# Attention layer: the evacuation of the value accumulator (`encode`) moves from the Vector engine to the Scalar engine

A Trainium2 kernel in raw Bass, reviewed for correctness before it was run.

## The reference

~~~python
import numpy as np
import jax
import jax.numpy as jnp
def _softmax(x, axis=-1):
    return jax.nn.softmax(x, axis=axis)
def _gelu(x):
    return jax.nn.gelu(x, approximate=True)
def _silu(x):
    return jax.nn.silu(x)
def _sigmoid(x):
    return jax.nn.sigmoid(x)
def _layernorm(x, axis=-1, eps=1e-05):
    m = jnp.mean(x, axis=axis, keepdims=True)
    v = jnp.var(x, axis=axis, keepdims=True)
    return (x - m) / jnp.sqrt(v + eps)
def _scatter_add(tgt, idx, src, axis=0):
    return tgt.at[idx].add(src)
def _segment_sum(src, seg, n):
    return jax.ops.segment_sum(src, seg, n)
kernel_name = 'mk_hybrid_d1_jaxref_r8_468520'
def setup_inputs(seed: int=0):
    np.random.seed(seed)
    _w = jnp.asarray
    def _L0_attn_a_setup():
        import jax, jax.numpy as jnp
        import numpy as np
        EPS = 1e-05
        CHUNK = 128
        def lightning_attn(q, k, v, ld, chunk=CHUNK):
            b, n, h, d = q.shape
            nc = n // chunk
            idx = jnp.arange(chunk)
            diff = idx[:, None] - idx[None, :]
            mask = diff >= 0
            D = jnp.exp(ld[:, None, None] * jnp.where(mask, diff, 0)) * mask
            q_decay = jnp.exp(ld[None, :] * (idx + 1)[:, None])
            k_decay = jnp.exp(ld[None, :] * (chunk - 1 - idx)[:, None])
            chunk_decay = jnp.exp(ld * chunk)
            qc = jnp.moveaxis(q.reshape(b, nc, chunk, h, d), 1, 0)
            kc = jnp.moveaxis(k.reshape(b, nc, chunk, h, d), 1, 0)
            vc = jnp.moveaxis(v.reshape(b, nc, chunk, h, d), 1, 0)
            def step(S, inp):
                qb, kb, vb = inp
                scores = jnp.einsum('bchd,bshd->bhcs', qb, kb) * D[None]
                o_intra = jnp.einsum('bhcs,bshd->bchd', scores, vb)
                o_inter = jnp.einsum('bchd,bhde->bche', qb, S) * q_decay[None, :, :, None]
                S_new = chunk_decay[None, :, None, None] * S + jnp.einsum('bshd,bshe->bhde', kb * k_decay[None, :, :, None], vb)
                return (S_new, o_intra + o_inter)
            S0 = jnp.zeros((b, h, d, d), dtype=q.dtype)
            S_final, oc = jax.lax.scan(step, S0, (qc, kc, vc))
            out = jnp.moveaxis(oc, 0, 1).reshape(b, n, h, d)
            return (out, S_final)
        def group_rmsnorm_fused_gate(o, gate, w, num_heads):
            b, n, d = o.shape
            hd = d // num_heads
            o = o * jax.nn.sigmoid(gate)
            og = o.reshape(b, n, num_heads, hd)
            og = og * jax.lax.rsqrt(jnp.mean(og * og, axis=-1, keepdims=True) + EPS)
            return og.reshape(b, n, d) * w
        key = jax.random.key(seed)
        ks = jax.random.split(key, 10)
        B, N, D, H = (2, 512, 256, 16)
        HD = D // H
        s = 1.0 / np.sqrt(D)
        x = jax.random.normal(ks[0], (B, N, D), dtype=jnp.float32)
        log_decay = -jax.random.uniform(ks[1], (H,), dtype=jnp.float32, minval=0.01, maxval=1.0)
        Wq = jax.random.normal(ks[2], (D, D), dtype=jnp.float32) * s
        Wk = jax.random.normal(ks[3], (D, D), dtype=jnp.float32) * s
        Wv = jax.random.normal(ks[4], (D, D), dtype=jnp.float32) * s
        Wo = jax.random.normal(ks[5], (D, D), dtype=jnp.float32) * s
        Wg1 = jax.random.normal(ks[6], (D, HD), dtype=jnp.float32) * s
        Wg2 = jax.random.normal(ks[7], (HD, D), dtype=jnp.float32) / np.sqrt(HD)
        norm_w = jnp.ones((D,), dtype=jnp.float32)
        return {'x': x, 'log_decay': log_decay, 'Wq': Wq, 'Wk': Wk, 'Wv': Wv, 'Wo': Wo, 'Wg1': Wg1, 'Wg2': Wg2, 'norm_w': norm_w}
    _L0_attn_a_in = _L0_attn_a_setup()
    def _L0_attn_b_setup():
        import jax, jax.numpy as jnp
        import numpy as np
        B, T, C = (4, 256, 256)
        N, K = (16, 4)
        G, H = (N // K, C // N)
        def _rmsnorm(x):
            var = jnp.mean(jnp.square(x.astype(jnp.float32)), axis=-1, keepdims=True)
            return (x * jax.lax.rsqrt(var + 1e-06)).astype(x.dtype)
        def _sine_table(features, length, max_timescale=10000.0):
            fraction = jnp.arange(0, features, 2, dtype=jnp.float32) / features
            timescale = max_timescale ** fraction
            sinusoid = jnp.einsum('i,j->ij', jnp.arange(length).astype(jnp.float32), 1.0 / timescale, precision=jax.lax.Precision.HIGHEST)
            sinusoid = jnp.concatenate([sinusoid, sinusoid], axis=-1)
            return (jnp.sin(sinusoid), jnp.cos(sinusoid))
        def _rotate_half(x):
            x1, x2 = jnp.split(x, 2, axis=-1)
            return jnp.concatenate([-x2, x1], axis=-1)
        key = jax.random.key(seed)
        kx, kq, kk, kv, ko = jax.random.split(key, 5)
        q_std = float(np.sqrt(2.0 / (5.0 * C)))
        o_std = 2.0 / 24 / float(np.sqrt(N * H))
        return {'x': jax.random.normal(kx, (B, T, C), dtype=jnp.float32), 'Wq': jax.random.normal(kq, (C, N * H), dtype=jnp.float32) * q_std, 'Wk': jax.random.normal(kk, (C, K * H), dtype=jnp.float32) * q_std, 'Wv': jax.random.normal(kv, (C, K * H), dtype=jnp.float32) * q_std, 'Wout': jax.random.normal(ko, (N * H, C), dtype=jnp.float32) * o_std}
    _L0_attn_b_in = _L0_attn_b_setup()
    def _L0_ffn_setup():
        import jax, jax.numpy as jnp
        import numpy as np
        NUM_EXPERTS = 32
        TOP_K = 8
        THRESHOLD = 0.8
        HIDDEN = 256
        INTER = 96
        key = jax.random.key(seed)
        k1, k2, k3, k4 = jax.random.split(key, 4)
        hidden_states = jax.random.normal(k1, (2, 128, HIDDEN), jnp.float32)
        gate_weight = jax.random.normal(k2, (NUM_EXPERTS, HIDDEN), jnp.float32) * 0.02
        gate_up_proj = jax.random.normal(k3, (NUM_EXPERTS, 2 * INTER, HIDDEN), jnp.float32) * 0.02
        down_proj = jax.random.normal(k4, (NUM_EXPERTS, HIDDEN, INTER), jnp.float32) * 0.02
        return {'hidden_states': hidden_states, 'gate_weight': gate_weight, 'gate_up_proj': gate_up_proj, 'down_proj': down_proj}
    _L0_ffn_in = _L0_ffn_setup()
    _d = {'L0_attn_a_x': _L0_attn_a_in['x'], 'L0_attn_a_log_decay': _L0_attn_a_in['log_decay'], 'L0_attn_a_Wq': _L0_attn_a_in['Wq'], 'L0_attn_a_Wk': _L0_attn_a_in['Wk'], 'L0_attn_a_Wv': _L0_attn_a_in['Wv'], 'L0_attn_a_Wo': _L0_attn_a_in['Wo'], 'L0_attn_a_Wg1': _L0_attn_a_in['Wg1'], 'L0_attn_a_Wg2': _L0_attn_a_in['Wg2'], 'L0_attn_a_norm_w': _L0_attn_a_in['norm_w'], 'L0_attn_b_Wq': _L0_attn_b_in['Wq'], 'L0_attn_b_Wk': _L0_attn_b_in['Wk'], 'L0_attn_b_Wv': _L0_attn_b_in['Wv'], 'L0_attn_b_Wout': _L0_attn_b_in['Wout'], 'L0_ffn_gate_weight': _L0_ffn_in['gate_weight'], 'L0_ffn_gate_up_proj': _L0_ffn_in['gate_up_proj'], 'L0_ffn_down_proj': _L0_ffn_in['down_proj']}
    _x0 = _d['L0_attn_a_x']
    _d['L0_attn_a_x'] = jax.random.normal(jax.random.fold_in(jax.random.key(seed), 1), (4, 512, 256), dtype=_x0.dtype)
    del _x0
    return _d
def reference(L0_attn_a_x, L0_attn_a_log_decay, L0_attn_a_Wq, L0_attn_a_Wk, L0_attn_a_Wv, L0_attn_a_Wo, L0_attn_a_Wg1, L0_attn_a_Wg2, L0_attn_a_norm_w, L0_attn_b_Wq, L0_attn_b_Wk, L0_attn_b_Wv, L0_attn_b_Wout, L0_ffn_gate_weight, L0_ffn_gate_up_proj, L0_ffn_down_proj):
    def _L0_attn_a_ref(x, log_decay, Wq, Wk, Wv, Wo, Wg1, Wg2, norm_w):
        import jax, jax.numpy as jnp
        import numpy as np
        EPS = 1e-05
        CHUNK = 128
        def lightning_attn(q, k, v, ld, chunk=CHUNK):
            b, n, h, d = q.shape
            nc = n // chunk
            idx = jnp.arange(chunk)
            diff = idx[:, None] - idx[None, :]
            mask = diff >= 0
            D = jnp.exp(ld[:, None, None] * jnp.where(mask, diff, 0)) * mask
            q_decay = jnp.exp(ld[None, :] * (idx + 1)[:, None])
            k_decay = jnp.exp(ld[None, :] * (chunk - 1 - idx)[:, None])
            chunk_decay = jnp.exp(ld * chunk)
            qc = jnp.moveaxis(q.reshape(b, nc, chunk, h, d), 1, 0)
            kc = jnp.moveaxis(k.reshape(b, nc, chunk, h, d), 1, 0)
            vc = jnp.moveaxis(v.reshape(b, nc, chunk, h, d), 1, 0)
            def step(S, inp):
                qb, kb, vb = inp
                scores = jnp.einsum('bchd,bshd->bhcs', qb, kb) * D[None]
                o_intra = jnp.einsum('bhcs,bshd->bchd', scores, vb)
                o_inter = jnp.einsum('bchd,bhde->bche', qb, S) * q_decay[None, :, :, None]
                S_new = chunk_decay[None, :, None, None] * S + jnp.einsum('bshd,bshe->bhde', kb * k_decay[None, :, :, None], vb)
                return (S_new, o_intra + o_inter)
            S0 = jnp.zeros((b, h, d, d), dtype=q.dtype)
            S_final, oc = jax.lax.scan(step, S0, (qc, kc, vc))
            out = jnp.moveaxis(oc, 0, 1).reshape(b, n, h, d)
            return (out, S_final)
        def group_rmsnorm_fused_gate(o, gate, w, num_heads):
            b, n, d = o.shape
            hd = d // num_heads
            o = o * jax.nn.sigmoid(gate)
            og = o.reshape(b, n, num_heads, hd)
            og = og * jax.lax.rsqrt(jnp.mean(og * og, axis=-1, keepdims=True) + EPS)
            return og.reshape(b, n, d) * w
        b, n, d = x.shape
        H = log_decay.shape[0]
        hd = d // H
        q = jax.nn.silu(jnp.einsum('bnd,de->bne', x, Wq).reshape(b, n, H, hd))
        k = jax.nn.silu(jnp.einsum('bnd,de->bne', x, Wk).reshape(b, n, H, hd))
        v = jax.nn.silu(jnp.einsum('bnd,de->bne', x, Wv).reshape(b, n, H, hd))
        o, _ = lightning_attn(q, k, v, log_decay)
        o = o.reshape(b, n, d)
        gate = jnp.einsum('bnk,kd->bnd', jnp.einsum('bnd,dk->bnk', x, Wg1), Wg2)
        o = group_rmsnorm_fused_gate(o, gate, norm_w, H)
        return jnp.einsum('bnd,de->bne', o, Wo)
    def _L0_attn_b_ref(x, Wq, Wk, Wv, Wout):
        import jax, jax.numpy as jnp
        import numpy as np
        B, T, C = (4, 256, 256)
        N, K = (16, 4)
        G, H = (N // K, C // N)
        def _rmsnorm(x):
            var = jnp.mean(jnp.square(x.astype(jnp.float32)), axis=-1, keepdims=True)
            return (x * jax.lax.rsqrt(var + 1e-06)).astype(x.dtype)
        def _sine_table(features, length, max_timescale=10000.0):
            fraction = jnp.arange(0, features, 2, dtype=jnp.float32) / features
            timescale = max_timescale ** fraction
            sinusoid = jnp.einsum('i,j->ij', jnp.arange(length).astype(jnp.float32), 1.0 / timescale, precision=jax.lax.Precision.HIGHEST)
            sinusoid = jnp.concatenate([sinusoid, sinusoid], axis=-1)
            return (jnp.sin(sinusoid), jnp.cos(sinusoid))
        def _rotate_half(x):
            x1, x2 = jnp.split(x, 2, axis=-1)
            return jnp.concatenate([-x2, x1], axis=-1)
        b, t, c = x.shape
        q = _rmsnorm(x @ Wq)
        k = _rmsnorm(x @ Wk)
        v = x @ Wv
        q = q.reshape(b, t, K, G, H)
        k = k.reshape(b, t, K, H)
        v = v.reshape(b, t, K, H)
        sin, cos = _sine_table(H, t)
        qcos, qsin = (cos[None, :, None, None, :], sin[None, :, None, None, :])
        kcos, ksin = (cos[None, :, None, :], sin[None, :, None, :])
        q = (q * qcos + _rotate_half(q) * qsin).astype(q.dtype)
        k = (k * kcos + _rotate_half(k) * ksin).astype(k.dtype)
        scale = jax.lax.rsqrt(jnp.array(H, dtype=jnp.float32)).astype(q.dtype)
        q = q * scale
        logits = jnp.einsum('btkgh,bskh->bkgts', q, k)
        probs = jax.nn.softmax(logits.astype(jnp.float32), axis=-1).astype(logits.dtype)
        enc = jnp.einsum('bkgts,bskh->btkgh', probs, v)
        return enc.reshape(b, t, N * H) @ Wout
    def _L0_ffn_ref(hidden_states, gate_weight, gate_up_proj, down_proj):
        import jax, jax.numpy as jnp
        import numpy as np
        NUM_EXPERTS = 32
        TOP_K = 8
        THRESHOLD = 0.8
        HIDDEN = 256
        INTER = 96
        B, S, H = hidden_states.shape
        x = hidden_states.reshape(-1, H)
        logits = x @ gate_weight.T
        probs = jax.nn.softmax(logits.astype(jnp.float32), axis=-1).astype(logits.dtype)
        top_vals, top_idx = jax.lax.top_k(probs, TOP_K)
        renorm = top_vals / jnp.clip(jnp.sum(top_vals, axis=-1, keepdims=True), 1e-12)
        cum = jnp.cumsum(renorm, axis=-1)
        num_keep = jnp.minimum(jnp.sum((cum < THRESHOLD).astype(jnp.int32), axis=-1) + 1, TOP_K)
        active = jnp.arange(TOP_K)[None, :] < num_keep[:, None]
        rw = top_vals * active.astype(top_vals.dtype)
        rw = rw / jnp.clip(jnp.sum(rw, axis=-1, keepdims=True), 1e-12)
        combine = jnp.sum(jax.nn.one_hot(top_idx, NUM_EXPERTS, dtype=rw.dtype) * rw[..., None], axis=1)
        def body(acc, params):
            w_gu, w_d, ce = params
            gu = x @ w_gu.T
            g, u = jnp.split(gu, 2, axis=-1)
            h = jax.nn.silu(g) * u
            return (acc + h @ w_d.T * ce[:, None], None)
        out, _ = jax.lax.scan(body, jnp.zeros_like(x), (gate_up_proj, down_proj, combine.T))
        return out.reshape(B, S, H)
    x = L0_attn_a_x
    x = x + _L0_attn_a_ref(_layernorm(x, axis=-1), L0_attn_a_log_decay, L0_attn_a_Wq, L0_attn_a_Wk, L0_attn_a_Wv, L0_attn_a_Wo, L0_attn_a_Wg1, L0_attn_a_Wg2, L0_attn_a_norm_w)
    x = x + _L0_ffn_ref(_layernorm(x, axis=-1), L0_ffn_gate_weight, L0_ffn_gate_up_proj, L0_ffn_down_proj)
    x = x + _L0_attn_b_ref(_layernorm(x, axis=-1), L0_attn_b_Wq, L0_attn_b_Wk, L0_attn_b_Wv, L0_attn_b_Wout)
    x = x + _L0_ffn_ref(_layernorm(x, axis=-1), L0_ffn_gate_weight, L0_ffn_gate_up_proj, L0_ffn_down_proj)
    return x
_drawn_inputs = setup_inputs
def setup_inputs(seed=0):
    import zlib
    import numpy as np
    out = dict(_drawn_inputs(seed))
    spreads = {'L0_attn_a_norm_w': (1.0, 0.2)}
    factors = {'L0_attn_b_Wq': 8.0,
     'L0_attn_b_Wk': 8.0,
     'L0_attn_b_Wv': 4.704,
     'L0_attn_b_Wout': 4.678,
     'L0_ffn_gate_weight': 8.0,
     'L0_ffn_gate_up_proj': 8.0,
     'L0_ffn_down_proj': 8.0}
    for name, (base, spread) in spreads.items():
        noise = np.random.default_rng([zlib.crc32(name.encode()), seed]).standard_normal(out[name].shape)
        drawn = base * np.exp(spread * noise) if base else spread * noise
        out[name] = jnp.asarray(drawn.astype(out[name].dtype))
    for name, factor in factors.items():
        out[name] = (out[name] * factor).astype(out[name].dtype)
    return out
~~~

## The kernel before

This version passed the check below.

Parts that the change does not touch are left out, as marked.

~~~python
from contextlib import ExitStack, contextmanager
import concourse.bass as bass
import numpy as np
from concourse import mybir
F32 = mybir.dt.float32
F32R = mybir.dt.float32r
I32 = mybir.dt.int32
U32 = mybir.dt.uint32
ALU = mybir.AluOpType
ACT = mybir.ActivationFunctionType
AX = mybir.AxisListType
P = 128
B, N, D = 4, 512, 256
TT = N // P
NT = B * TT
KD = D // P
H, HD = 16, 16
KV = 4
G = H // KV
PAD = 32
E, TOPK, KEEP = 32, 8, 0.8
RANKS = TOPK - 1
assert (TOPK - 1) / TOPK > KEEP
INTER = 96
QKV = D + 2 * KV * HD
ROW = D + 2 * E
ROOM = NT * P + P
DUMMY = E * ROOM
NOWHERE = 1 << 20
CLASSES = 4
COVERED = [int(n * TT * RANKS) + (E if n < B else 0) for n in (2, 3, 3.5, B)]
STORED = DUMMY + E * P
PARTS_AT = 212960
RESULTS = 22
LATER = 11
RESULTS_AT = PARTS_AT - RESULTS * 2 * D * 4
TILES = NT * RANKS + E
COVERED[-1] = TILES
PHASES = ((1, 24), (2, 28), (3, TILES - 52))
WIDE = E * 2 * INTER
AREA = 4 * TT * H * HD + TT * QKV + 3 * 4 * TT * KV * HD
PASSES = (("hi", "hi"), ("hi", "lo"), ("lo", "hi"))
@contextmanager
def signals(nc):
    given = []
    def sem(name):
        given.append(nc.alloc_semaphore(name))
# ... lines 48 to 51 left out
class Area:
    def __init__(self, nc, ctx, name, columns):
        ctx.enter_context(nc.sbuf_tensor(name, [P, columns], F32))
# ... lines 55 to 65 left out
def loaded_parts(nc, ctx, name, shape):
    hi = ctx.enter_context(nc.sbuf_tensor(f"{name}_hi", shape, F32R))
# ... lines 68 to 89 left out
def lightning(nc, X, ident, ps, d, routing, xs_dram, tables_loaded, first_loads, x_loaded):
    HH = H // KD
    QUADS = H // 4
    UNITS = QUADS * TT
    HT2 = TT // 2
    W = HT2 * P
    STEPS_AHEAD = UNITS // 2
    DRAIN = 11
    FINAL = 2 * QUADS + 2
    BY_ACT = 40
    with ExitStack() as ctx:
        signal = ctx.enter_context(signals(nc))
        def sb(n, shape, dt=F32):
            return ctx.enter_context(nc.sbuf_tensor(f"a_{n}", shape, dt))
# ... lines 104 to 178 left out
        def some(count):
            return not isinstance(count, int) or count > 0
        def exists(chunk):
            return not isinstance(chunk, int) or 0 <= chunk < NT
        def first(b):
            return isinstance(b, int) and b == 0
# ... lines 185 to 189 left out
        def steps_at(unit):
            for f in range(B - 1):
                step = unit - (f + 1) * UNITS - FINAL
                if 0 <= step < routing.STEPS:
                    yield step, f
        def scatters_at(unit):
# ... lines 196 to 207 left out
        def is_next(u, b):
            return not (last(b) and u >= STEPS_AHEAD)
        def x_half(g, h, b):
            return X[:, bass.ds(b * TT + h * HT2, HT2), :]
        def split_loaded(eng, loads, loaded):
            eng.wait_ge(loaded, 16 * len(loads))
            for w, raw, _ in loads:
                nc.scalar.copy(w.hi[:, :, :], raw[:, :, :]).then_inc(w_hi_done, 1)
        def split_rest(eng, loads, before):
            for i, (w, raw, _) in enumerate(loads):
# ... lines 218 to 232 left out
        def _(pe):
            def project(s, g):
# ... lines 235 to 241 left out
                if s in (2, 3):
                    if s == 2:
                        norm.wait_low(pe, g, KD - 1)
                        pe.wait_ge(w_lo_done, len(early))
                    elif not alone:
                        pe.wait_ge(q_sb, g + 1)
                    for m in range(KD):
# ... lines 249 to 252 left out
                if s == 4:
                    if not alone:
                        pe.wait_ge(k_sb, g + 1)
                    product(nc, front[:, 0:W], [w_g1[:, k, :] for k in range(KD)], x, True,
# ... lines 257 to 297 left out
            def output(i, b):
# ... lines 299 to 320 left out
                if q == QUADS - 1:
                    ins.then_inc(o_ready, 1)
            def finish(n, q, b):
                c = TT * b + n
                if q == 1 and exists(c - 3):
# ... lines 326 to 346 left out
            def body(b):
                for u in range(UNITS):
# ... lines 349 to 352 left out
                    if u >= 1:
                        output(u - 1, b)
                    elif not first(b):
                        output(UNITS - 1, b - 1)
                    finish(n, q, b)
                    if is_next(u, b):
                        g, h = next_half(u, b)
# ... lines 360 to 373 left out
            for u in range(UNITS, UNITS + DRAIN):
                finish(u // QUADS, u % QUADS, B - 1)
                route(UNITS * (B - 1) + u)
        @block.scalar
        def _(act):
            def project(s, g, h):
                front, cols = front_of(s, g), slice(h * W, (h + 1) * W)
                if s == 1:
                    act.wait_ge(norm.turned, KD * (g + 1))
                    nc.scalar.copy(xt.hi[:, :, :],
                                   front.rearrange("p (k n) -> p k n", k=KD)).then_inc(norm.hi_ready, KD)
                if s == 2:
# ... lines 386 to 392 left out
                if s == 4:
                    act.wait_ge(g1_ready, g + 1)
                    nc.scalar.copy(g1[:, :], front[:, 0:W]).then_inc(g1_sb, 1)
                if s in (5, 7):
                    t = (s - 5) // 2
# ... lines 398 to 402 left out
                if s == 6:
                    act.wait_ge(gate_ready, g + 1)
                    nc.scalar.activation(gate[:, HT2 * h:HT2 * (h + 1), :],
                                         front.rearrange("p (t n) -> p t n", t=HT2),
                                         ACT.Sigmoid).then_inc(gate_sb, 1)
            def finish(n, q, b):
                c = TT * b + n
                if q == 0 and exists(c - 1):
                    act.wait_ge(o_ready, c)
                    if some(c - 2):
                        act.wait_ge(o_turned, c - 2)
                    nc.scalar.copy(o_t[:, (n - 1) % 2, :], ps[:, bank_o, :]).then_inc(o_sb, 1)
                if q == 3 and exists(c - 2):
                    act.wait_ge(og_turned, c - 1)
                    if some(c - 2):
                        act.wait_ge(y_ready, c - 2)
                    nc.scalar.copy(og_t.hi[:, :, :],
                                   ps[:, bank_y, 0:D].rearrange("p (k n) -> p k n", k=KD)).then_inc(og_hi, 1)
            def mask(unit):
# ... lines 422 to 431 left out
            def body(b):
                for u in range(UNITS):
                    mask(UNITS * b + u + 1)
                    finish(u // QUADS, u % QUADS, b)
                    if is_next(u, b):
                        g, h = next_half(u, b)
# ... lines 438 to 459 left out
            for u in range(UNITS, UNITS + DRAIN):
                finish(u // QUADS, u % QUADS, B - 1)
                route(UNITS * (B - 1) + u)
        @block.gpsimd
        def _(pool):
            def mask(u, b):
# ... lines 466 to 474 left out
                nc.gpsimd.tensor_tensor(q_mask[:, q % 2, :, :], src, rows, ALU.mult).then_inc(mask_ready, 1)
            def finish(n, q, b):
                c = TT * b + n
                if q in (0, 1) and exists(c - 2):
# ... lines 479 to 490 left out
            def body(b):
                for u in range(UNITS):
                    if u + 1 < UNITS:
                        mask(u + 1, b)
                    elif not last(b):
                        mask(0, b + 1)
                    finish(u // QUADS, u % QUADS, b)
                    if u % STEPS_AHEAD == STEPS_AHEAD - 1 and not last(b):
                        norm.invert(pool, 2 * b + u // STEPS_AHEAD + 2)
                    route(UNITS * b + u)
# ... lines 501 to 514 left out
            for u in range(UNITS, UNITS + DRAIN):
                finish(u // QUADS, u % QUADS, B - 1)
                route(UNITS * (B - 1) + u)
        @block.vector
        def _(dve):
# ... lines 520 to 548 left out
            def own_blocks(n, b):
                dve.wait_ge(outer_ready, (TT - 1) * b + n + 1)
                if n == 0 and not first(b):
                    dve.wait_ge(o_ready, TT * b)
                    dve.wait_ge(state_ready, (TT - 2) * b)
# ... lines 554 to 559 left out
            def next_state(n, b):
# ... lines 561 to 568 left out
                ins.then_inc(state_ready, 1)
            def finish(n, q, b):
                c = TT * b + n
                if q == 0 and exists(c - 3):
# ... lines 573 to 612 left out
            def body(b):
                for u in range(UNITS):
# ... lines 615 to 620 left out
                    if q == 3 and 1 <= n < TT - 1:
                        next_state(n, b)
                    finish(n, q, b)
                    if is_next(u, b):
                        g, h = next_half(u, b)
                        project(u % STEPS_AHEAD, g, h, b + (1 if h == 0 else 0))
                    if u % STEPS_AHEAD == STEPS_AHEAD - 1 and not last(b):
                        if first(b) and u < STEPS_AHEAD:
                            dve.wait_ge(x_loaded[1], 16)
# ... lines 630 to 649 left out
            for u in range(UNITS, UNITS + DRAIN):
                finish(u // QUADS, u % QUADS, B - 1)
                route(UNITS * (B - 1) + u)
class Norm:
# ... lines 654 to 688 left out
    def scale(self, eng, f, x):
        if not (isinstance(f, int) and f == 0):
            eng.wait_ge(self.turned, KD * f)
        eng.wait_ge(self.rstd_ready, f + 1)
# ... lines 693 to 701 left out
    def high(self, eng, f, k, xt, bank):
        eng.wait_ge(self.turned, KD * f + k + 1)
        self.nc.scalar.copy(xt.hi[:, k, :], bank[:, 0:self.tiles * P]).then_inc(self.hi_ready, 1)
    def low(self, eng, f, k, xt, bank):
        eng.wait_ge(self.hi_ready, KD * f + k + 1)
# ... lines 707 to 724 left out
class Routing:
    STEPS = 15
    PLACED = 13
    RINGS = 2
    ALL = TT * RANKS
# ... lines 730 to 796 left out
    CONSTANTS = 5
# ... lines 798 to 851 left out
    def scalar(self, act, step, f, banks):
        nc = self.nc
        if step in (4, 5):
            k = step - 4
            act.wait_ge(self.turned, KD * f + k + 1)
            nc.scalar.copy(self.xt[:, k, :], banks[k]).then_inc(self.xt_ready, 1)
        if step == 7:
            act.wait_ge(self.shifted, f + 1)
# ... lines 860 to 1007 left out
    def list_tiles(self, dve, step, n, tiles):
# ... lines 1009 to 1012 left out
        Q = (1, 2, CLASSES)[n]
# ... lines 1014 to 1082 left out
class Results:
    RING = 2
    FOLDS = RANKS.bit_length()
# ... lines 1086 to 1118 left out
def experts(nc, ident, ps, name, routing, w_gu, w_d, xs_dram, results, steps_at, scatters_at, results_at, loads_at,
            adds_at, out_rows, wait_weights):
    RING = 8
    PAIRS = TILES // 2
    LAST = len(PHASES) - 1
    GU = 2 * INTER
    FLUSH = 4
    PADS_AT = 17
    PADS = 4
    LOADED = [COVERED[sum(t >= n for n in (2 * TT, 3 * TT, 3 * TT + TT // 2))] // 2 for t in range(NT)]
    with ExitStack() as ctx:
        signal = ctx.enter_context(signals(nc))
        def sb(n, shape, dt=F32):
            return ctx.enter_context(nc.sbuf_tensor(f"{name}_{n}", shape, dt))
# ... lines 1133 to 1164 left out
        def _(sp):
# ... lines 1166 to 1185 left out
            def load_results(t):
                if t == 0 or LOADED[t] > LOADED[t - 1]:
                    results.wait_scattered(sp, LOADED[t])
                results.load(sp, t)
                if out_rows is not None and t >= results.RING:
                    store(t - results.RING)
            def store(t):
# ... lines 1193 to 1195 left out
            for u in range(PAIRS + 6 * TT):
# ... lines 1197 to 1200 left out
                for t in loads_at(u):
                    load_results(t)
            if out_rows is not None:
                for t in range(NT - results.RING, NT):
                    store(t)
# ... lines 1206 to 1260 left out
        def _(act):
            def keep_x(u):
                act.wait_ge(turned, u + 1)
                if u >= 2:
                    act.wait_ge(gu_ready, u - 1)
                nc.scalar.copy(xts[:, u % 2, :], ps[:, bank_x[u % 2], :]).then_inc(xt_sb, 1)
            def silu(u):
                act.wait_ge(gu_ready, u + 1)
# ... lines 1269 to 1272 left out
            def keep_hidden(u):
                act.wait_ge(h_turned, u + 1)
                if u >= 2:
                    act.wait_ge(down_ready, u - 1)
                nc.scalar.copy(hts[:, u % 2, :], ps[:, bank_h, 0:2 * P]).then_inc(ht_sb, 1)
            def keep_result(u):
                act.wait_ge(down_ready, u + 1)
                results.wait_free(act, u)
                nc.scalar.copy(results.ys[:, results.at(u), :, :],
                               ps[:, bank_y[u % 2], :].rearrange("p (j n) -> p j n", j=2)).then_inc(y_ready, 1)
            for u in range(PAIRS + FLUSH):
# ... lines 1284 to 1333 left out
def attention(nc, X, ident, ps, d, area, turned_area, routing, xs_dram, results, load_down):
    PAIRS = H // 2
    SRC = 4 * HD
    GROUP = TT * 2
    UNITS = KV * GROUP
    ROT = D + KV * HD
    HEADS = H + KV
    STEPS = UNITS // 2
    RING = 4
    LATE = 5
    TURNS = 26
    AFTER = (1, 3, 4)
    with ExitStack() as ctx:
        signal = ctx.enter_context(signals(nc))
        def sb(n, shape, dt=F32):
            return ctx.enter_context(nc.sbuf_tensor(f"b_{n}", shape, dt))
# ... lines 1350 to 1372 left out
        probs = sb("probs", [P, RING, 2, N])
        enc = sb("enc", [P, N])
        rsum = sb("rsum", [P, TT, G])
        heads = sb("heads", [P, TT, D])
# ... lines 1377 to 1388 left out
        v_copied = sem("v_copied")
        logits_ready, exp_done, values_done = sem("logits_ready"), sem("exp_done"), sem("values_done")
        enc_sb, enc_turned, rsum_ready, head_ready = (sem("enc_sb"), sem("enc_turned"), sem("rsum_ready"),
                                                      sem("head_ready"))
        heads_turned, heads_hi, heads_lo = sem("heads_turned"), sem("heads_hi"), sem("heads_lo")
        y_ready, y_added = sem("y_ready"), sem("y_added")
        w_loaded, w_hi_done, w_lo_done = sem("w_loaded"), sem("w_hi_done"), sem("w_lo_done")
        VEC = norm.steps + 6 * TT
        FINISH = 10
        bank_values, bank_out = 6, 7
        banks_route = [ps[:, 4, :], ps[:, 5, :], ps[:, 4, :], ps[:, 7, :]]
        ROUTE = {10: 0, 11: 1, 12: 2, 16: 4, 17: 5, 18: 6, 20: 7, 22: 8, 24: 9, 26: 10, 29: 11, 30: 12, 31: 13}
        ROUTE_LAST = {10: 0, 11: 1, 12: 2, 13: 4, 14: 5, 15: 6, 16: 7, 17: 8, 18: 9, 19: 10, 21: 11, 22: 12, 23: 13, 24: 14}
        LATE_PAIRS = range(TILES // 2 - LATER, TILES // 2)
# ... lines 1403 to 1471 left out
        def _(pe):
            def prepare(slot, f):
                if slot == 6:
                    if not first(f):
                        pe.wait_ge(q_parts, PAIRS * f)
                        pe.wait_ge(k_parts, KV * f)
# ... lines 1478 to 1512 left out
            def logits(u, b):
                g, st, jp = u // GROUP, u // 2 % TT, u % 2
                if u % GROUP == 0:
                    pe.wait_ge(q_parts, PAIRS * b + 2 * g + 2)
                    pe.wait_ge(k_parts, KV * b + g + 1)
                if u < 2 and first(b):
                    pe.wait_ge(q_parts, LATE)
                    pe.wait_ge(k_parts, (LATE + 1) // 2)
                if u >= 2 or not first(b):
                    pe.wait_ge(exp_done, UNITS * b + u - 1)
                for j in range(2):
# ... lines 1524 to 1527 left out
            def values(i, b):
                g, st = i // TT, i % TT
                if st == 0:
                    pe.wait_ge(v_copied, KV * b + g + 1)
                    if g >= 1 or not first(b):
                        pe.wait_ge(enc_sb, KV * b + g)
                pe.wait_ge(exp_done, UNITS * b + 2 * i + 2)
                for j in range(G):
                    ins = nc.tensor.matmul(ps[j * PAD:(j + 1) * PAD, bank_values, :], v_pad[:, st, g, :],
                                           probs[:, (2 * i + j // 2) % RING, j % 2, :], start=(st == 0),
                                           stop=(st == TT - 1), skip_group_check=True)
                ins.then_inc(values_done, 1)
            def turn_values(g, b):
                pe.wait_ge(enc_sb, KV * b + g + 1)
                if g == KV - 1 and b >= 1:
                    pe.wait_ge(routing.counted, b)
                if g >= 1:
                    pe.wait_ge(head_ready, KV * b + g)
                elif not first(b):
                    pe.wait_ge(y_added, 2 * b)
                for t in range(TT):
                    ins = nc.tensor.transpose(ps[:, bank_out, t * P:(t + 1) * P], enc[:, t * P:(t + 1) * P],
                                              ident[:, :])
                ins.then_inc(enc_turned, 1)
            def turn_heads(y, b):
                if y == 0:
# ... lines 1554 to 1563 left out
            def project(y, b):
# ... lines 1565 to 1571 left out
                ins.then_inc(y_ready, 1)
            def finish(slot, b):
                if slot == 3:
                    turn_values(KV - 1, b)
# ... lines 1576 to 1583 left out
            def body(b, more):
                for u in range(UNITS):
                    logits(u, b)
                    if u >= RING - 1 and u % 2 == 1:
                        values(u // 2 - 1, b)
                    elif u == 1 and not first(b):
                        values(STEPS - 1, b - 1)
                    if u % GROUP == 3 and u > GROUP:
                        turn_values(u // GROUP - 1, b)
                    if u in AFTER:
                        turn(b, LATE + AFTER.index(u))
                    if not first(b):
                        finish(u, b - 1)
                    if more:
                        prepare(u, b + 1)
                    for step, f in steps_at(u, b):
                        if step == 4:
                            pe.wait_ge(qkv_sb, TT * min(b + 2, B))
                            pe.wait_ge(q_parts, PAIRS * (b + 1))
                            pe.wait_ge(k_parts, KV * (b + 1))
                        if step == 11:
                            pe.wait_ge(head_ready, KV * b + u // GROUP)
                        routing.tensor(pe, step, f, banks_route)
            for slot in range(UNITS):
                prepare(slot, 0)
            batches(body)
            values(STEPS - 1, B - 1)
            for slot in range(FINISH):
                finish(slot, B - 1)
        @block.scalar
        def _(act):
            def prepare(slot, f):
                if slot == 7:
                    for k in range(KD):
                        norm.high(act, f, k, xt, ps[:, 4 + k, :])
                if 10 <= slot < 10 + TT:
                    t = slot - 10
                    if t == 0 and not first(f):
                        act.wait_ge(v_copied, KV * f)
                    act.wait_ge(qkv_ready, TT * f + t + 1)
                    nc.scalar.activation(squares[:, t, :], ps[:, 4 + t % 2, 0:ROT], ACT.Square).then_inc(squares_done, 1)
                    nc.scalar.copy(raw[:, t, :], ps[:, 4 + t % 2, 0:QKV]).then_inc(qkv_sb, 1)
                if slot == 21:
                    act.wait_ge(rotated, f + 1)
                    nc.scalar.copy(q_rows[:, :, :, 0:HD].bitcast(F32R), by_head(raw_q)).then_inc(q_hi, 1)
                if slot == 22:
                    nc.scalar.copy(q_rows[:, :, :, HD:2 * HD].bitcast(F32R), by_head(raw_q)).then_inc(q_hi, 1)
                if slot == 23:
                    for r in range(4):
                        nc.scalar.copy(k_rows[:, :, :, r, 0, :].bitcast(F32R), by_head(raw_k)).then_inc(k_hi, 1)
                if TURNS < slot <= TURNS + LATE:
                    q_out(f, slot - TURNS - 1)
            def q_out(f, i):
                act.wait_ge(q_turned, PAIRS * f + i + 1)
                nc.scalar.copy(q_t[:, i, :], ps[:, turn_bank(f, i), :]).then_inc(q_parts, 1)
            def finish(slot, b):
                if slot in (5, 8):
                    y = 0 if slot == 5 else 1
                    act.wait_ge(heads_turned, 2 * b + y + 1)
                    if y == 1:
                        act.wait_ge(y_ready, 2 * b + 1)
                    nc.scalar.copy(heads_t.hi[:, :, :],
                                   heads_bank(y, b).rearrange("p (k n) -> p k n", k=KD)).then_inc(heads_hi, 1)
            def body(b, more):
                for u in range(UNITS):
                    if not first(b):
                        finish(u, b - 1)
                    if u - 1 in AFTER:
                        q_out(b, LATE + AFTER.index(u - 1))
                    if more:
                        prepare(u, b + 1)
                    act.wait_ge(logits_ready, UNITS * b + u + 1)
                    if u == 0 and first(b):
                        results.wait_scattered(act, TILES // 2)
                    if u >= RING or not first(b):
                        act.wait_ge(values_done, STEPS * b + u // 2 - 1)
                    nc.scalar.activation(probs[:, u % RING, :, :], ps[:, 2 * (u % 2):2 * (u % 2) + 2, :], ACT.Exp,
                                         scale=float(HD) ** -0.5).then_inc(exp_done, 1)
                    for step, f in steps_at(u, b):
                        routing.scalar(act, step, f, banks_route)
            act.wait_ge(w_loaded, 16)
            nc.scalar.copy(w_qkv.hi[:, :], w_qkv_raw[:, :]).then_inc(w_hi_done, 1)
            act.wait_ge(const_loaded, 16 * len(consts))
            for slot in range(UNITS):
                prepare(slot, 0)
            nc.scalar.copy(w_out.hi[:, :, :], w_out_raw[:, :, :]).then_inc(w_hi_done, 1)
            nc.scalar.activation(warm[:, :], cos[:, 0, 0:1], ACT.Exp)
            batches(body)
            for slot in range(FINISH):
                finish(slot, B - 1)
        @block.gpsimd
        def _(pool):
            def prepare(slot, f):
                if slot == 1 and not first(f):
                    norm.invert(pool, f)
                if slot == 16:
                    pool.wait_ge(mean_ready, f + 1)
                    nc.gpsimd.tensor_tensor(rrms[:, :, :], mean_sq[:, :, :], root[:, :, :],
                                            ALU.pow).then_inc(rrms_ready, 1)
            def body(b, more):
                for u in range(UNITS):
                    if more:
                        prepare(u, b + 1)
                    for step, f in steps_at(u, b):
                        routing.gpsimd(pool, step, f)
                    for v in results_at(u, b):
                        results.scatter(pool, v)
                    for f, k in scatters_at(u, b):
                        routing.scatter(pool, f, k, xs_dram)
            norm.exponent(pool)
            routing.exponent(pool)
            nc.gpsimd.memset(root[:, :, :], -0.5).then_inc(root_set, 1)
            norm.invert(pool, 0)
            nc.gpsimd.memset(v_pad[:, :, :, :], 0.0).then_inc(zeroed, 1)
            pool.wait_ge(zeroed, 1)
            nc.gpsimd.memset(v_pad[:, :, :, HD:HD + 1], 1.0).then_inc(zeroed, 1)
            pool.wait_ge(root_set, 1)
            for slot in range(UNITS):
                prepare(slot, 0)
                for v in results_at(slot, -1):
                    results.scatter(pool, v)
            batches(body)
        @block.vector
        def _(dve):
            half = HD // 2
            def rotate(t, f, steps):
# ... lines 1710 to 1715 left out
                dve.wait_ge(qkv_sb, TT * f + t + 1)
                if t > 0 or not first(f):
                    steps.settle()
                steps(nc.vector.tensor_tensor(cos_term, rows, table(cos, 0, HD), ALU.mult))
# ... lines 1720 to 1724 left out
            def prepare(slot, f, done):
# ... lines 1726 to 1730 left out
                if slot == 5:
                    if not first(f):
                        dve.wait_ge(q_turned, PAIRS * f)
                    norm.scale(dve, f, x_of(f))
# ... lines 1735 to 1739 left out
                    dve.wait_ge(squares_done, TT * f + t + 1)
                    steps(nc.vector.tensor_reduce(ssq[:, 0, t:t + 1], squares[:, t, 0:D], AX.X, ALU.add))
                    steps(nc.vector.tensor_reduce(ssq[:, 1, t:t + 1], squares[:, t, D:ROT], AX.X, ALU.add))
                if slot == 10 + TT:
                    steps.settle()
                    nc.vector.tensor_scalar(mean_sq[:, 0, :], ssq[:, 0, :], 1.0 / D, 1e-6, ALU.mult, ALU.add)
                    nc.vector.tensor_scalar(mean_sq[:, 1, :], ssq[:, 1, :], 1.0 / (KV * HD), 1e-6, ALU.mult,
                                            ALU.add).then_inc(mean_ready, 1)
                if 11 <= slot < 11 + TT:
                    rotate(slot - 11, f, steps)
                if 12 <= slot < 12 + TT:
                    t = slot - 12
                    steps(nc.vector.tensor_tensor(raw[:, t, 0:ROT], term1[:, t, :], term2[:, t, :], ALU.add))
                if slot == 11 + TT:
                    steps.settle()
                if slot == 17:
                    dve.wait_ge(rrms_ready, f + 1)
                    nc.vector.tensor_tensor(raw_q, raw_q, rrms[:, 0, :, None].broadcast_to([P, TT, D]), ALU.mult)
                    nc.vector.tensor_tensor(raw_k, raw_k, rrms[:, 1, :, None].broadcast_to([P, TT, KV * HD]),
                                            ALU.mult).then_inc(rotated, 1)
                if slot == 23:
                    dve.wait_ge(q_hi, 2 * f + 1)
                    dve.wait_ge(rotated, f + 1)
                    for c in (2, 3):
                        ins = nc.vector.tensor_tensor(q_rows[:, :, :, c * HD:(c + 1) * HD], by_head(raw_q),
                                                      q_rows[:, :, :, 0:HD], ALU.subtract)
                    ins.then_inc(q_stacked, 1)
                if slot == 24:
                    dve.wait_ge(q_hi, 2 * (f + 1))
                    dve.wait_ge(k_hi, 4 * (f + 1))
                    for r in range(4):
                        ins = nc.vector.tensor_tensor(k_rows[:, :, :, r, 1, :], by_head(raw_k), k_rows[:, :, :, 0, 0, :],
                                                      ALU.subtract)
                    ins.then_inc(k_stacked, 1)
                    assert steps.n == VEC, steps.n
                if TURNS < slot <= TURNS + LATE:
                    k_out(f, slot - TURNS - 1)
                if slot in (25, 26, 27):
                    copy_v(slot - 25)
                return steps.n
            def copy_v(g):
                o = ROT + g * HD
                nc.vector.tensor_copy(v_pad[:, :, g, 0:HD], raw[:, :, o:o + HD]).then_inc(v_copied, 1)
            def k_out(f, i):
                if i % 2 == 0:
                    dve.wait_ge(k_turned, KV * f + i // 2 + 1)
                    nc.vector.tensor_copy(k_t[:, i // 2, :], ps[:, turn_bank(f, i) + 1, :]).then_inc(k_parts, 1)
            def encode(g, b):
                dve.wait_ge(values_done, STEPS * b + TT * (g + 1))
                if g >= 1 or not first(b):
                    dve.wait_ge(enc_turned, KV * b + g)
                nc.vector.tensor_copy(enc[:, :], ps[:, bank_values, :]).then_inc(enc_sb, 1)
            def normalise(g, b):
                dve.wait_ge(enc_turned, KV * b + g + 1)
                if g == 0 and not first(b):
                    dve.wait_ge(heads_turned, 2 * b)
                values = ps[:, bank_out, :].rearrange("p (t j e) -> p t j e", t=TT, j=G)
                nc.vector.reciprocal(rsum[:, :, :], values[:, :, :, HD]).then_inc(rsum_ready, 1)
                dve.wait_ge(rsum_ready, KV * b + g + 1)
                nc.vector.tensor_tensor(by_head(heads[:, :, :])[:, :, g * G:(g + 1) * G, :], values[:, :, :, 0:HD],
                                        rsum[:, :, :, None].broadcast_to([P, TT, G, HD]),
                                        ALU.mult).then_inc(head_ready, 1)
            def add_out(y, b):
                dve.wait_ge(y_ready, 2 * b + y + 1)
                x = X[:, bass.ds(b * TT + 2 * y, 2), :]
                nc.vector.tensor_tensor(x, x, project_bank(y, b).rearrange("p (t n) -> p t n", t=2),
                                        ALU.add).then_inc(y_added, 1)
            def finish(slot, b):
                if slot == 1:
                    encode(KV - 1, b)
                if slot == 3:
                    normalise(KV - 1, b)
                if slot in (5, 8):
                    y = 0 if slot == 5 else 1
                    dve.wait_ge(heads_hi, 2 * b + y + 1)
                    nc.vector.tensor_tensor(heads_t.lo[:, :, :],
                                            heads_bank(y, b).rearrange("p (k n) -> p k n", k=KD),
                                            heads_t.hi[:, :, :].bitcast(F32), ALU.subtract).then_inc(heads_lo, 1)
                if slot == 6:
                    add_out(0, b)
                if slot == 9:
                    add_out(1, b)
            def body(b, more):
                done = 0
                for u in range(UNITS):
                    if u % GROUP == 1 and u > GROUP:
                        encode(u // GROUP - 1, b)
                    if u % GROUP == 4 and u > GROUP:
                        normalise(u // GROUP - 1, b)
                    if not first(b):
                        finish(u, b - 1)
                    if u == 1:
                        copy_v(KV - 1)
                    if u - 1 in AFTER:
                        k_out(b, LATE + AFTER.index(u - 1))
                    if more:
                        done = prepare(u, b + 1, done)
                    for step, f in steps_at(u, b):
                        if step == 0:
                            dve.wait_ge(y_added, 2 * (f + 1))
                        routing.vector(dve, step, f, banks_route)
                    for t in adds_at(u, b):
                        results.add(dve, t)
            done = 0
            routing.set_constants()
            for slot in range(UNITS):
                for t in adds_at(slot, -1):
                    results.add(dve, t)
                if slot == 23:
                    dve.wait_ge(zeroed, 2)
                done = prepare(slot, 0, done)
                if slot == 5:
                    dve.wait_ge(w_hi_done, 1)
                    nc.vector.tensor_tensor(w_qkv.lo[:, :], w_qkv_raw[:, :], w_qkv.hi[:, :].bitcast(F32),
                                            ALU.subtract).then_inc(w_lo_done, 1)
            dve.wait_ge(w_hi_done, 2)
            nc.vector.tensor_tensor(w_out.lo[:, :, :], w_out_raw[:, :, :], w_out.hi[:, :, :].bitcast(F32),
                                    ALU.subtract).then_inc(w_lo_done, 1)
            batches(body)
            for slot in range(FINISH):
                finish(slot, B - 1)
def program(nc, d, out):
    x_rows = d["x"].rearrange("b (t p) n -> p (b t) n", p=P)
    out_rows = out.rearrange("b (t p) n -> p (b t) n", p=P)
    with ExitStack() as ctx:
        signal = ctx.enter_context(signals(nc))
        def sb(n, shape, dt=F32):
            return ctx.enter_context(nc.sbuf_tensor(n, shape, dt))
        X = sb("X", [P, NT, D])
        ident = sb("ident", [P, P])
        ps = ctx.enter_context(nc.psum_tensor("ps", [P, 8, N], F32))
        w_gu = sb("w_gu", [P, KD, WIDE])
        area = Area(nc, ctx, "area", AREA)
        w_d = {use: Placer(area, use).take("w_d", [P, E * D], F32) for use in ("f", "g")}
# ... lines 1874 to 1880 left out
        xs_dram = nc.dram_tensor("expert_rows", (STORED, ROW), F32, kind="Internal").ap()
        y_dram = nc.dram_tensor("result_rows", (NT * P * RANKS, D), F32, kind="Internal").ap()
# ... lines 1883 to 1944 left out
        for use in ("f", "g"):
            with signals(nc) as of_routing, ExitStack() as held:
                def take(n, shape, dt=F32):
                    return held.enter_context(nc.sbuf_tensor(n, shape, dt))
# ... lines 1949 to 1969 left out
def constants():
# ... lines 1971 to 1974 left out
    c["causal"] = (i[None, :] >= i[:, None]).astype(f)
    c["ahead"] = np.broadcast_to((i + 1).astype(f), (P, P)).copy()
    c["left"] = (P - 1 - i).astype(f)[:, None].copy()
    c["upper"] = (i[:, None] < i[None, :]).astype(f)
    c["all_ones"] = np.ones((P, P), f)
    i2 = 2 * i[:, None] + np.arange(2)[None, :]
    c["iota"] = i2.astype(f)
    c["first_row"] = np.broadcast_to((np.arange(E) * ROOM + 1).astype(f), (P, E)).copy()
    c["carry"] = c["first_row"] * (i == 0).astype(f)[:, None]
    c["dummy"] = (DUMMY + P * np.maximum(i2 - (PHASES[-1][1] - E), 0)).astype(f)
    c["shift"] = (P * i2).astype(f) - c["dummy"]
    c["first"] = c["first_row"] - f(1)
    c["expert"] = np.broadcast_to(np.tile(np.arange(E), CLASSES).astype(f), (P, CLASSES * E)).copy()
# ... lines 1988 to 2017 left out
def kernel(**inputs):
# ... lines 2019 to 2022 left out
    d = {k: nc.dram_tensor(f"in_{k}", a.shape, mybir.dt.from_np(a.dtype), kind="ExternalInput").ap()
         for k, a in arrays.items()}
    out = nc.dram_tensor("out_0", (B, N, D), F32, kind="ExternalOutput").ap()
# ... lines 2026 to 2029 left out
~~~

## The change

The attention phase copies each head group's value accumulator from PSUM bank 6 into `enc` before the tensor engine turns it. The change gives that copy to the Scalar engine, which takes work off the Vector engine's queue. The waits on `values_done` and `enc_turned` and the increment of `enc_sb` move with it. On the Scalar engine the copy is issued after the unit's `Exp`, so that the exponentials feeding the tensor engine are not delayed.

~~~diff
--- before.py
+++ after.py
@@ -1635,9 +1635,16 @@
                     q_out(f, slot - TURNS - 1)
             def q_out(f, i):
                 act.wait_ge(q_turned, PAIRS * f + i + 1)
                 nc.scalar.copy(q_t[:, i, :], ps[:, turn_bank(f, i), :]).then_inc(q_parts, 1)
+            def encode(g, b):
+                act.wait_ge(values_done, STEPS * b + TT * (g + 1))
+                if g >= 1 or not first(b):
+                    act.wait_ge(enc_turned, KV * b + g)
+                nc.scalar.copy(enc[:, :], ps[:, bank_values, :]).then_inc(enc_sb, 1)
             def finish(slot, b):
+                if slot == 1:
+                    encode(KV - 1, b)
                 if slot in (5, 8):
                     y = 0 if slot == 5 else 1
                     act.wait_ge(heads_turned, 2 * b + y + 1)
                     if y == 1:
@@ -1645,9 +1652,9 @@
                     nc.scalar.copy(heads_t.hi[:, :, :],
                                    heads_bank(y, b).rearrange("p (k n) -> p k n", k=KD)).then_inc(heads_hi, 1)
             def body(b, more):
                 for u in range(UNITS):
-                    if not first(b):
+                    if not first(b) and u != 1:
                         finish(u, b - 1)
                     if u - 1 in AFTER:
                         q_out(b, LATE + AFTER.index(u - 1))
                     if more:
@@ -1658,8 +1665,12 @@
                     if u >= RING or not first(b):
                         act.wait_ge(values_done, STEPS * b + u // 2 - 1)
                     nc.scalar.activation(probs[:, u % RING, :, :], ps[:, 2 * (u % 2):2 * (u % 2) + 2, :], ACT.Exp,
                                          scale=float(HD) ** -0.5).then_inc(exp_done, 1)
+                    if u % GROUP == 1 and u > GROUP:
+                        encode(u // GROUP - 1, b)
+                    if not first(b) and u == 1:
+                        finish(u, b - 1)
                     for step, f in steps_at(u, b):
                         routing.scalar(act, step, f, banks_route)
             act.wait_ge(w_loaded, 16)
             nc.scalar.copy(w_qkv.hi[:, :], w_qkv_raw[:, :]).then_inc(w_hi_done, 1)
@@ -1783,13 +1794,8 @@
             def k_out(f, i):
                 if i % 2 == 0:
                     dve.wait_ge(k_turned, KV * f + i // 2 + 1)
                     nc.vector.tensor_copy(k_t[:, i // 2, :], ps[:, turn_bank(f, i) + 1, :]).then_inc(k_parts, 1)
-            def encode(g, b):
-                dve.wait_ge(values_done, STEPS * b + TT * (g + 1))
-                if g >= 1 or not first(b):
-                    dve.wait_ge(enc_turned, KV * b + g)
-                nc.vector.tensor_copy(enc[:, :], ps[:, bank_values, :]).then_inc(enc_sb, 1)
             def normalise(g, b):
                 dve.wait_ge(enc_turned, KV * b + g + 1)
                 if g == 0 and not first(b):
                     dve.wait_ge(heads_turned, 2 * b)
@@ -1804,10 +1810,8 @@
                 x = X[:, bass.ds(b * TT + 2 * y, 2), :]
                 nc.vector.tensor_tensor(x, x, project_bank(y, b).rearrange("p (t n) -> p t n", t=2),
                                         ALU.add).then_inc(y_added, 1)
             def finish(slot, b):
-                if slot == 1:
-                    encode(KV - 1, b)
                 if slot == 3:
                     normalise(KV - 1, b)
                 if slot in (5, 8):
                     y = 0 if slot == 5 else 1
@@ -1821,10 +1825,8 @@
                     add_out(1, b)
             def body(b, more):
                 done = 0
                 for u in range(UNITS):
-                    if u % GROUP == 1 and u > GROUP:
-                        encode(u // GROUP - 1, b)
                     if u % GROUP == 4 and u > GROUP:
                         normalise(u // GROUP - 1, b)
                     if not first(b):
                         finish(u, b - 1)
~~~

## The check

The check is the build for the chip, then a run in the instruction-level simulator with its race detector on. The run must end, and the outputs must be finite and agree with the reference within bounds. The ways it can end:

A. it passes
B. a data race: two accesses to the same memory (SBUF, PSUM or DRAM) that nothing orders, a PSUM bank conflict among them
C. a semaphore race: a wait that different increments can meet, or an increment or clear that is not ordered with a wait and can change what the wait sees
D. deadlock or hang: instructions wait on each other for ever, whether the build finds the cycle, the simulator stops, or the run times out
E. NaN or inf turns up in an output or on the way
F. wrong values: finite, but they differ from the reference by more than the check allows
G. a read of memory that was never written or still holds another tile's data, or an access out of bounds
H. the build refuses the kernel: no space, an operand or instruction that the hardware rules do not allow, or a check of the builder such as low-precision accumulation
I. the chip stops the program with an error

## The review, before the run

The constants are UNITS=32, GROUP=8, STEPS=16, RING=4, KV=4, TT=4.

**Bank 6 and `enc`: safe.** PE fills bank 6 in `values`. The new ACT copy waits `values_done >= 16b+4(g+1)`. The next group's first matmul waits `pe.wait_ge(enc_sb, KV * b + g)`. Rewriting `enc` waits `enc_turned >= 4b+g`, and the transposes wait `enc_sb`. ACT is now the only incrementer of `enc_sb`, still four per batch.

**Deadlock: none found.**
- At u=9 PE runs `logits(9)` and then `values(3)`, which needs `exp_done >= 32b+8`. ACT has issued `Exp` 9 before it waits for `values_done >= 16b+4`, so the wait is met. u=17 and u=25 behave alike.
- At u=17 ACT needs `enc_turned >= 4b+1`, which PE gives at u=11.
- At u=1 of a later batch, `values(15, b-1)` needs `exp_done >= 32b`, already reached. The ACT copy then waits `values_done >= 16b`.
- `u != 1` stops `finish(1)` from running twice on ACT. The tail loop still runs slot 1 for the last batch.

**`probs` ring: safe.** The `Exp` waits are unchanged.

**Numerics and layout: safe.** This is an fp32 copy of the same [128, 512] region, and all four 32-partition strips are written by `values`.

**What the Vector engine lost.** The removed `encode` also made DVE wait on `values_done`. DVE still writes `v_pad`, the stationary operand of `values`, in `copy_v`. `v_pad` has no batch index, and `copy_v` has no wait of its own:
`nc.vector.tensor_copy(v_pad[:, :, g, 0:HD], raw[:, :, o:o + HD]).then_inc(v_copied, 1)`.
Each rewrite for the next batch must therefore follow the current batch's last read of that group through some other DVE wait.

- g=0 at slot 25: `normalise(0)` at u=12 waits `enc_turned >= 4b+1`, which PE raises after values 0 to 3. Ordered.
- g=1 at slot 26: `normalise(1)` at u=20 covers values 4 to 7. Ordered.
- g=2 at slot 27: `normalise(2)` comes only at u=28, too late. In the same slot, however, `k_out(f, 0)` runs before `copy_v` and waits `k_turned >= 4f+1`. PE raises that in its turn of pair 0, around slot 26, after `values(11)` at u=25. Ordered, though only by this side effect.
- g=3 at u=1 of the next body, `if u == 1: copy_v(KV - 1)`. Its readers are `values(12..15, b-1)`. `values(14)` is issued at PE u=31, and `values(15)` at u=1 of batch b through `values(STEPS - 1, b - 1)`. Before the change, DVE's `finish(1, b-1)` ran `encode(3, b-1)` just before this copy and waited `values_done >= 16b`. That was the guard.

After the change, DVE's `finish` does nothing at slots 0 and 1. The last visible DVE wait on attention PE progress is `k_out(b, 4)` at slot 31 of the previous body (`k_turned >= 4b+3`). That proves PE progress only to about u=30 or 31. `normalise(3, b-1)` is at slot 3, after the copy.

The first b=1 body could hide a wait in the omitted lines of `prepare` slot 0. In the last batch `more` should be false, so `prepare` is absent there. Routing steps start at u=10, and `results.add` concerns expert results. Nothing visible there covers `values(15)`.

So at b=1, u=1, DVE may overwrite `v_pad[:, 3, 3, 0:16]` with batch 1's values while PE has yet to read batch 0's for `values(15, 0)`. The new `encode` on ACT cannot help. The Trainium skill's "Trainium Architecture — The Big Picture" says engines have separate instruction streams that meet only through semaphores, and before `copy_v(KV - 1)` DVE waits on nothing ACT signals after that copy. The converse direction, `v_copied` before the new batch's read, is fine.

This is a write-after-read conflict in SBUF between DVE and PE. If it went unreported, the last 128 keys of group 3 would be weighted with the wrong batch's values.

**Least trusted place:** `copy_v(KV - 1)` at u=1 on the Vector engine.

Chances: A 5%, B 86%, C 1%, D 2%, E 0.5%, F 4%, G 0.5%, H 0.5%, I 0.5%.

Forecast: B

## The result

The version failed with a data race.

~~~text
RaceCondition: Single-core race (core 0)
WRITE(b_v_pad) without proper synchronization with prior op READ(b_v_pad) which is PE instruction #2192, but this WRITE is only synchronized with PE instructions through #2186.
Prior Instruction I-14212 :  PE Matmult out=[dt.float32@ps_set+396288:[[4096, 32], [1, 512]]] in=[dt.float32@b_probs_set+1536:[[4096, 128], [1, 512]], dt.float32@b_v_pad_set+352:[[512, 128], [1, 32]]] start_tensor_calc=False stop_tensor_calc=False tile_size=(128, 32) tile_position=(0, 96)  update:S[b_values_done]++1
Current Instruction I-16600 : DVE TensorCopy out=[dt.float32@b_v_pad_set+96:[[512, 128], [128, 4], [1, 16]]] in=[dt.float32@b_raw_13761_set+368:[[1536, 128], [384, 4], [1, 16]]]  update:S[b_v_copied]++1
~~~

## The repair

A later version passed the same check. Against the failing version:

~~~diff
--- before.py
+++ after.py
@@ -1535,18 +1535,20 @@
                 for j in range(G):
                     ins = nc.tensor.matmul(ps[j * PAD:(j + 1) * PAD, bank_values, :], v_pad[:, st, g, :],
                                            probs[:, (2 * i + j // 2) % RING, j % 2, :], start=(st == 0),
                                            stop=(st == TT - 1), skip_group_check=True)
                 ins.then_inc(values_done, 1)
             def turn_values(g, b):
                 pe.wait_ge(enc_sb, KV * b + g + 1)
                 if g == KV - 1 and b >= 1:
                     pe.wait_ge(routing.counted, b)
+                if g == KV - 2 and last(b):
+                    pe.wait_ge(routing.counted, b)
                 if g >= 1:
                     pe.wait_ge(head_ready, KV * b + g)
                 elif not first(b):
                     pe.wait_ge(y_added, 2 * b)
                 for t in range(TT):
                     ins = nc.tensor.transpose(ps[:, bank_out, t * P:(t + 1) * P], enc[:, t * P:(t + 1) * P],
                                               ident[:, :])
                 ins.then_inc(enc_turned, 1)
             def turn_heads(y, b):
@@ -1780,21 +1782,23 @@
                     dve.wait_ge(k_hi, 4 * (f + 1))
                     for r in range(4):
                         ins = nc.vector.tensor_tensor(k_rows[:, :, :, r, 1, :], by_head(raw_k), k_rows[:, :, :, 0, 0, :],
                                                       ALU.subtract)
                     ins.then_inc(k_stacked, 1)
                     assert steps.n == VEC, steps.n
                 if TURNS < slot <= TURNS + LATE:
                     k_out(f, slot - TURNS - 1)
                 if slot in (25, 26, 27):
-                    copy_v(slot - 25)
+                    copy_v(slot - 25, f)
                 return steps.n
-            def copy_v(g):
+            def copy_v(g, f):
+                if not first(f):
+                    dve.wait_ge(values_done, STEPS * (f - 1) + TT * (g + 1))
                 o = ROT + g * HD
                 nc.vector.tensor_copy(v_pad[:, :, g, 0:HD], raw[:, :, o:o + HD]).then_inc(v_copied, 1)
             def k_out(f, i):
                 if i % 2 == 0:
                     dve.wait_ge(k_turned, KV * f + i // 2 + 1)
                     nc.vector.tensor_copy(k_t[:, i // 2, :], ps[:, turn_bank(f, i) + 1, :]).then_inc(k_parts, 1)
             def normalise(g, b):
                 dve.wait_ge(enc_turned, KV * b + g + 1)
                 if g == 0 and not first(b):
@@ -1825,19 +1829,19 @@
                     add_out(1, b)
             def body(b, more):
                 done = 0
                 for u in range(UNITS):
                     if u % GROUP == 4 and u > GROUP:
                         normalise(u // GROUP - 1, b)
                     if not first(b):
                         finish(u, b - 1)
                     if u == 1:
-                        copy_v(KV - 1)
+                        copy_v(KV - 1, b)
                     if u - 1 in AFTER:
                         k_out(b, LATE + AFTER.index(u - 1))
                     if more:
                         done = prepare(u, b + 1, done)
                     for step, f in steps_at(u, b):
                         if step == 0:
                             dve.wait_ge(y_added, 2 * (f + 1))
                         routing.vector(dve, step, f, banks_route)
                     for t in adds_at(u, b):
~~~

## Which parts matter

Each of these was run through the same check:

- only the part of the repair at lines 1544 to 1544 (from `if g >= 1:`) of the failing version: failed with a data race, as before
- the repair without its part at lines 1544 to 1544 (from `if g >= 1:`) of the failing version: failed with a data race ("PsumBankConflict: PSUM bank conflict (core 0): PE WRITE(ps) and the earlier DVE READ(ps) both use PSUM bank 7, partitions 0-31, and nothing orders them: the earlier instruction is DVE instruction #1530 and engine PE is only synchronized with DVE instructions through #1528. Two engines may not access one 2048-byte PSUM bank within the same 32-partition quadrant at the same time, reads included and whether or not their bytes overlap (here partitions 0-127 on DVE and 0-127 on PE): the bank is one single-ported RAM per partition and the hardware does not arb")

## Why

**What the message names.** `v_pad` has 512 columns per partition: 128 per `st` and 32 per `g`.
- The write starts at 96 = 3·32 and steps 128 four times, so it is `copy_v(3)`. That is the call `if u == 1: copy_v(KV - 1)` on the Vector engine.
- The read starts at 352 = 2·128 + 3·32, so it is `st` 2, `g` 3. Tile position (0, 96) is `j` 3, the last matmul of `values(14)`.
- PE issues `values(u // 2 - 1)` at odd `u`, so `values(14)` comes at u=31. The write comes at u=1 of a later body. The message does not name the batch.

**The cause.** `v_pad` has no batch index. Each `copy_v(3)` must therefore follow `values(12..15)` of the batch before.

In the passing version the Vector engine ran `finish(1, b-1)` just ahead of `copy_v(3)`. That called `encode(3, b-1)`, which waited `values_done >= 16(b-1) + 16 = 16b`. This wait was written for bank 6, but it also guarded `v_pad`. The change moved it to the Scalar engine, and `copy_v` had no wait of its own.

The Vector engine was then known to follow PE only through #2186, short of #2192. The shown code fits an edge from `k_out(b, 4)` at slot 31, but PE's turning code is left out, so that edge is not proved. `values(15)`, issued by PE at u=1, was not covered by any shown wait either.

**The repair of this fault.** `copy_v(g, f)` now waits `values_done >= STEPS * (f - 1) + TT * (g + 1)` when `f` is not the first batch. For g=3 that is 16f, the same count the removed `encode` gave. It is a true order from PE to the Vector engine, so it cures the fault. The run with this part alone no longer reports `v_pad`. The waits for g 0 to 2 were not run apart. Shown waits already appear to order those groups (for g 2, if PE's left-out turning follows `values(11)`), so they may only make the order explicit.

**A second fault, hidden behind the first.** With only the `copy_v` waits, the run fails on PSUM bank 7: a PE write against a Vector read. The line `if g == KV - 2 and last(b):` with `pe.wait_ge(routing.counted, b)` removes it. Alone, that line leaves the first race as it was. Both parts are needed.

The likely reason is the other half of the moved function. `enc_sb` used to be raised by the Vector engine, in its program order. When PE saw it, every earlier Vector read had finished. Raised by the Scalar engine, it covers the Vector engine's work no further than the Scalar engine's own waits reach.

Bank 7 is both `bank_out` and the last entry of `banks_route`. If `ROUTE_LAST` is the last batch's schedule, as its name says, steps 11 to 14 run at u=21 to 24. The old `encode(2)` followed at u=25, and `turn_values(2)` writes bank 7 at u=27. Its remaining Vector wait, `head_ready >= 4b+2`, is met by `normalise(1)` at u=20, before those steps. In `ROUTE`, step 11 comes at u=29, after that turn, which fits the repair being limited to the last batch.

**Not settled.** The routing code is left out, so the exact bank 7 read is inferred from the wait that removes the report. No run shows why `values(14)` rather than `values(15)` was named.

## On a chip

Both faults could do harm on a chip. The Trainium skill's overview says engines meet only through semaphores, so the Vector engine could replace group 3 of `v_pad` before PE read it and yield finite wrong values; how often the timing would allow it is not shown. The skill's PSUM page says two engines in one bank and quadrant at the same time raise `PSUM_COLLISION`, and that colliding data may be wrong, so the bank 7 fault is not a mere checker objection either.

## The review in hindsight

The forecast and the cause were right. The deciding step was to ask what the Vector engine lost: the removed `encode` had waited `values_done >= 16b` just before `copy_v(KV - 1)`, and `v_pad` carries no batch index.

Two gaps remain. The review left PE's proven progress at "about u=30 or 31" and worked its example with `values(15)`. The tool named `values(14)`, issued at u=31, so both were exposed.

The larger gap lies beside "Bank 6 and `enc`: safe.", a verdict that no run contradicts. The review checked the count of `enc_sb` ("ACT is now the only incrementer of `enc_sb`, still four per batch") and did not ask what else the raising engine had vouched for. `enc_sb` had also told PE that the Vector engine was past its earlier reads, by the inference above the routing reads of bank 7 among them. The shown code pointed there: `bank_values, bank_out = 6, 7`, the entry `ps[:, 7, :]` in `banks_route`, `ROUTE_LAST` ending at u=24, and `turn_values(2)` at u=27 with `head_ready`, met at u=20, as its one wait on a semaphore that the Vector engine raises. The bank 7 conflict was missed.

## What to carry to other kernels

When an instruction moves to another engine, list what its old engine proved in both directions. Its wait may have guarded later writes on the old engine, and its increment may have vouched for earlier reads there. Matching counts on the moved semaphores do not show that either order survives. After the first race is repaired, look for a second from the same move: each failing run here reported a single race.
